# A change to a kernel

A Trainium2 kernel in raw Bass. Each change is traced through the code before it is run; then its result is given, and at the end why.

## The inputs

From the reference program:

~~~python
kernel_name = 'mk_prb_d1_jaxref_r4_b1caac'
_drawn_inputs = setup_inputs
def setup_inputs(seed: int=0):
    np.random.seed(seed)
    _w = jnp.asarray
    def _L0_attn_setup():
        import jax, jax.numpy as jnp
        import numpy as np
        H = 16
        G = 16
        R = 4
        WIN = 64
        NEG = -1000000000.0
        key = jax.random.key(seed)
        ks = jax.random.split(key, 9)
        dm, D = (256, 256 // H)
        s = 0.02
        return {'x': jax.random.normal(ks[0], (1, 512, dm), dtype=jnp.float32), 'Wq': jax.random.normal(ks[1], (dm, dm), dtype=jnp.float32) * s, 'Wk': jax.random.normal(ks[2], (dm, dm), dtype=jnp.float32) * s, 'Wv': jax.random.normal(ks[3], (dm, dm), dtype=jnp.float32) * s, 'Wo': jax.random.normal(ks[4], (dm, dm), dtype=jnp.float32) * s, 'Wck': jax.random.normal(ks[5], (G * D, D), dtype=jnp.float32) * s, 'Wcv': jax.random.normal(ks[6], (G * D, D), dtype=jnp.float32) * s, 'Wg': jax.random.normal(ks[7], (D, 3), dtype=jnp.float32) * s, 'bg': jnp.zeros((3,), dtype=jnp.float32)}
    _L0_attn_in = _L0_attn_setup()
    def _L0_ffn_setup():
        import jax, jax.numpy as jnp
        import numpy as np
        E = 8
        K = 2
        CAP_FACTOR = 1.0
        key = jax.random.key(seed)
        k0, k1, k2, k3 = jax.random.split(key, 4)
        B, S, M, H = (4, 512, 256, 1024)
        x = jax.random.normal(k0, (B, S, M), jnp.float32)
        wg = jax.random.normal(k1, (M, E), jnp.float32) * 0.02
        w1 = jax.random.normal(k2, (E, M, H), jnp.float32) * 0.02
        b1 = jnp.zeros((E, H), jnp.float32)
        w2 = jax.random.normal(k3, (E, H, M), jnp.float32) * 0.02
        b2 = jnp.zeros((E, M), jnp.float32)
        return {'x': x, 'wg': wg, 'w1': w1, 'b1': b1, 'w2': w2, 'b2': b2}
    _L0_ffn_in = _L0_ffn_setup()
    _d = {'L0_attn_x': _L0_attn_in['x'], 'L0_attn_Wq': _L0_attn_in['Wq'], 'L0_attn_Wk': _L0_attn_in['Wk'], 'L0_attn_Wv': _L0_attn_in['Wv'], 'L0_attn_Wo': _L0_attn_in['Wo'], 'L0_attn_Wck': _L0_attn_in['Wck'], 'L0_attn_Wcv': _L0_attn_in['Wcv'], 'L0_attn_Wg': _L0_attn_in['Wg'], 'L0_attn_bg': _L0_attn_in['bg'], 'L0_ffn_wg': _L0_ffn_in['wg'], 'L0_ffn_w1': _L0_ffn_in['w1'], 'L0_ffn_b1': _L0_ffn_in['b1'], 'L0_ffn_w2': _L0_ffn_in['w2'], 'L0_ffn_b2': _L0_ffn_in['b2']}
    _x0 = _d['L0_attn_x']
    _d['L0_attn_x'] = jax.random.normal(jax.random.fold_in(jax.random.key(seed), 1), (4, 2048, 256), dtype=_x0.dtype)
    del _x0
    return _d
def setup_inputs(seed=0):
    import zlib
    import numpy as np
    out = dict(_drawn_inputs(seed))
    spreads = {'L0_attn_bg': (0.0, 0.8), 'L0_ffn_b1': (0.0, 0.8), 'L0_ffn_b2': (0.0, 0.53)}
    factors = {'L0_attn_Wq': 8.0,
     'L0_attn_Wk': 8.0,
     'L0_attn_Wv': 6.656,
     'L0_attn_Wo': 6.631,
     'L0_attn_Wck': 8.0,
     'L0_attn_Wcv': 8.0,
     'L0_attn_Wg': 8.0,
     'L0_ffn_w1': 3.087}
    for name, (base, spread) in spreads.items():
        noise = np.random.default_rng([zlib.crc32(name.encode()), seed]).standard_normal(out[name].shape)
        drawn = base * np.exp(spread * noise) if base else spread * noise
        out[name] = jnp.asarray(drawn.astype(out[name].dtype))
    for name, factor in factors.items():
        out[name] = (out[name] * factor).astype(out[name].dtype)
    return out
~~~

## The kernel

This version passes the check below. Parts that the changes do not touch are left out, as marked.

~~~python
from contextlib import ExitStack
import concourse.bass as bass
from concourse import mybir
F32 = mybir.dt.float32
BF16 = mybir.dt.bfloat16
I32 = mybir.dt.int32
U32 = mybir.dt.uint32
ALU = mybir.AluOpType
ACT = mybir.ActivationFunctionType
AX = mybir.AxisListType
P = 128
B, T, DM = 4, 2048, 256
H, D = 16, 16
G = 16
NB = T // G
NT = T // P
CH = 512
# ... lines 18 to 53 left out
def step_plan(c, nxt, first=False):
# ... lines 55 to 61 left out
    ahead = ahead_of(nxt) if nxt is not None else []
    cost = {"scores": 430, "values": 900}
    room = sum(cost[b[0]] for b in base) - TAIL
    need, t = [], START
    for n_, (kind, r, kk) in enumerate(ahead):
# ... lines 67 to 71 left out
    for item in base:
        while done < len(ahead) and (need[done - RING] * scale if done >= RING else done * FIRST) <= pe:
            order.append(("ring",) + ahead[done])
# ... lines 75 to 78 left out
    order += [("ring",) + a for a in ahead[done:]]
# ... lines 80 to 91 left out
CONSUMER = {"scs": "A", "loc": "D", "S": "D", "maskT": "A", "out": "D"}
class Ring:
    def __init__(self):
        self.unit, self.freed, self.owners = 0, {"A": 0, "D": 0}, []
    def next(self, kind):
        before = self.owners[-RING] if len(self.owners) >= RING else None
        u = self.unit
        self.unit += 1
        self.freed[CONSUMER[kind]] += 1
        self.owners.append((CONSUMER[kind], self.freed[CONSUMER[kind]]))
# ... lines 102 to 109 left out
def ring_at_body():
    r = Ring()
    for kind, _, _ in PRO:
        r.next(kind)
    r.through([0])
    r.owners = [("D", r.freed["D"] - 1), ("A", r.freed["A"]), ("D", r.freed["D"])]
    return r
def ring_per_body():
    a, b = ring_at_body(), ring_at_body().through(range(1, 2 * NC + 1))
    return b.unit - a.unit, b.freed["A"] - a.freed["A"], b.freed["D"] - a.freed["D"]
RU, RA, RD = ring_per_body()
assert RU % RING == 0
UNITS_H = sum(units_of(c) for c in range(NC))
GROUPS_H = sum(c + 2 for c in range(NC))
def unit_before(ls):
    return sum(units_of(chunk_of(x)) for x in range(ls))
# ... lines 126 to 128 left out
def group_before(ls):
    return sum(chunk_of(x) + 2 for x in range(ls))
def land(eng, sem):
    eng.sem_inc(sem, 1)
def phase_a(nc, d, big):
    with ExitStack() as ctx:
        def sb(name, shape, dt=F32):
            return ctx.enter_context(nc.sbuf_tensor(name, shape, dt))
        def sem(name):
            return ctx.enter_context(nc.semaphore(name))
        bank = [ctx.enter_context(nc.psum_tensor(f"a_bank{i}", [P, CH], F32)) for i in range(8)]
        ident = sb("a_ident", [P, P])
        W = {n: sb(f"a_w{n}", [P, 2, DM]) for n in "qkv"}
        WCK = sb("a_wck", [P, G, P])
        WCV = sb("a_wcv", [P, G, P])
        WG = sb("a_wgate", [P, 3])
        WR = sb("a_wrouter", [P, 2, E])
        eps = sb("a_eps", [P, 1])
        xin = [sb(f"a_xin{i}", [P, 4, DM]) for i in range(2)]
        xn = [sb(f"a_xn{i}", [P, 4, DM]) for i in range(2)]
        xnT = [sb(f"a_xnT{i}", [P, 2, CH]) for i in range(2)]
        st = sb("a_st", [P, 4, 6])
        mv = sb("a_mv", [P, 4, 2])
        std = sb("a_std", [P, 4])
        rstd = sb("a_rstd", [P, 4])
        qT = sb("a_qT", [P, 2, CH])
        kT = sb("a_kT", [P, 2, T])
        vT = sb("a_vT", [P, 2, T])
        part = {n: [sb(f"a_{n}part{i}", [P, 3, 2, CH], BF16) for i in range(2)] for n in "qk"}
        rest = {n: sb(f"a_{n}rest", [P, 2, CH]) for n in "qk"}
        cpart = sb("a_cpart", [P, 3, 2, NB], BF16)
        crest = sb("a_crest", [P, 2, NB])
        vcT = sb("a_vcT", [P, 2, NB])
        const_in = sem("a_const_in")
        zeroed = sem("a_zeroed")
        x_in = [sem(f"a_x_in{i}") for i in range(2)]
        xn_out = [sem(f"a_xn_out{i}") for i in range(2)]
        part_out = [sem(f"a_part_out{i}") for i in range(2)]
        cpart_out = sem("a_cpart_out")
        stats1 = sem("a_stats1")
        stats = sem("a_stats")
        std_ok = sem("a_std_ok")
        rstd_ok = sem("a_rstd_ok")
        xn_ok = sem("a_xn_ok")
        ring_full = sem("a_ring_full")
        freed = {"A": sem("a_freed_act"), "D": sem("a_freed_dve")}
        proj = sem("a_proj")
        first_ok = sem("a_first_ok")
        rest_ok = sem("a_rest_ok")
        vT_ok = sem("a_vT_ok")
        second_ok = sem("a_second_ok")
# ... lines 180 to 195 stand in the diff
                "o (t p) m -> p (o t) m", p=P), xn[cc % 2][:, :, :]).then_inc(xn_out[cc % 2], 16)
        def store_parts(sp, b, cc):
            sp.wait_ge(third_ok, b * 18 + 4 * cc + 5)
            p = cc % 2
            for n, dst in (("q", "qp_d"), ("k", "kp_d")):
                for i in range(3):
                    sp.dma_start(d[dst][i, bass.ds(b * DM, DM), cc * CH:(cc + 1) * CH].rearrange(
                        "(f p) t -> p f t", p=P), part[n][p][:, i, :, :]).then_inc(part_out[p], 16)
        def d_v(b, cc, t2):
# ... lines 205 to 217 stand in the diff
        def _(sp):
            sp.dma_start(ident[:, :], d["ident_f"]).then_inc(const_in, 16)
            for n in "qkv":
                sp.dma_start(W[n][:, :, :], d["W" + n].rearrange("(k p) n -> p k n", p=P)).then_inc(const_in, 16)
            sp.dma_start(WR[:, :, :], d["wg"].rearrange("(k p) n -> p k n", p=P)).then_inc(const_in, 16)
            sp.wait_ge(zeroed, 2)
            for h in range(8):
                rows = slice(D * h, D * h + D)
# ... lines 226 to 248 stand in the diff
            sp.wait_ge(cpart_out, 48 + 48 * B)
        @blk.gpsimd
        def _(pool):
            for p in range(2):
                pool.sem_inc(xn_out[p], 16)
                pool.sem_inc(part_out[p], 96)
            pool.sem_inc(cpart_out, 48)
            pool.sem_inc(third_ok, 1)
            with pool.Fori(0, B) as b:
                for cc in range(4):
                    p = cc % 2
                    for m, (n, f) in enumerate((n, f) for n in "qk" for f in range(2)):
                        pool.wait_ge(rest_ok, b * 18 + 4 * cc + m + 2)
                        if m == 0:
                            pool.wait_ge(part_out[p], b * 192 + 96 * (cc // 2) + 96)
                        land(pool, landed["P"])
                        pool.tensor_copy(part[n][p][:, 1, f, :], rest[n][:, f, :]).then_inc(second_ok, 1)
                        pool.wait_ge(second_ok, b * 18 + 4 * cc + m + 1)
                        pool.tensor_tensor(part[n][p][:, 2, f, :], rest[n][:, f, :], part[n][p][:, 1, f, :],
                                           ALU.subtract).then_inc(third_ok, 1)
                for f in range(2):
                    pool.wait_ge(rest_ok, b * 18 + 18 + f)
                    if f == 0:
                        pool.wait_ge(cpart_out, b * 48 + 48)
                    land(pool, landed["P"])
                    pool.tensor_copy(cpart[:, 1, f, :], crest[:, f, :]).then_inc(second_ok, 1)
                    pool.wait_ge(second_ok, b * 18 + 17 + f)
                    pool.tensor_tensor(cpart[:, 2, f, :], crest[:, f, :], cpart[:, 1, f, :],
                                       ALU.subtract).then_inc(third_ok, 1)
        @blk.scalar
        def _(act):
# ... lines 280 to 293 stand in the diff
                        if n == "q":
                            act.copy(qT[:, f, :], full[:, :])
                        else:
                            act.copy(kT[:, f, cc * CH:(cc + 1) * CH], full[:, :])
# ... lines 298 to 310 stand in the diff
            dve.memset(WCV[:, :, :], 0.0).then_inc(zeroed, 1)
            dve.memset(eps[:, :], EPS).then_inc(zeroed, 1)
            dve.sem_inc(freed["D"], 2)
            dve.sem_inc(xn_ok, 2)
# ... lines 315 to 342 stand in the diff
                        dve.scalar_tensor_tensor(rest[n][:, f, :], bank[2 + m][:, :], 0.25 if n == "q" else 1.0,
                                                 part[n][p][:, 0, f, :], ALU.mult, ALU.subtract).then_inc(rest_ok, 1)
# ... lines 345 to 386 stand in the diff
                        else:
                            pe.wait_ge(vT_ok, b * 8 + 2 * cc + 1)
                        for k in range(2):
# ... lines 390 to 417 stand in the diff
                        for g in range(G):
# ... lines 419 to 429 stand in the diff
            return ctx.enter_context(nc.sbuf_tensor(name, shape, dt))
        def sem(name):
            return ctx.enter_context(nc.semaphore(name))
        TT = N // P
        pref = [ctx.enter_context(nc.psum_tensor(f"r_pref{k}", [P, TT, E], F32)) for k in range(2)]
        tot = [ctx.enter_context(nc.psum_tensor(f"r_tot{k}", [P, TT, E], F32)) for k in range(2)]
        bgt = sb("r_bg", [P, 3])
        iota8 = sb("r_iota8", [P, E])
        tri = sb("r_tri", [P, P], BF16)
        ones = sb("r_ones", [P, P], BF16)
        onesf = sb("r_onesf", [P, TT])
        tok2 = sb("r_tok2", [P, TT, 2])
        tokid = sb("r_tokid", [P, TT], I32)
        ga = sb("r_ga", [P, TT, 3])
        gm = sb("r_gm", [P, TT])
        top8 = sb("r_top8", [P, TT, 8])
        idx = sb("r_idx", [P, TT, 8], U32)
        idxf = sb("r_idxf", [P, TT, 2])
        ex = sb("r_ex", [P, TT])
        oh = sb("r_oh", [P, 2, TT, E], BF16)
        incl = sb("r_incl", [P, 2, E, TT])
        rank = sb("r_rank", [P, TT, E])
        pos = sb("r_pos", [P, TT, 2])
        ok = sb("r_ok", [P, TT, 2])
# ... lines 454 to 457 left out
        const_in = sem("r_const_in")
        seq = sem("r_seq")
# ... lines 460 to 470 left out
        landed = {e: sem(f"r_landed_{e}") for e in "PDT"}
        blk = ctx.enter_context(nc.Block())
        @blk.sync
        def _(sp):
            sp.dma_start(bgt[:, :], d["bg"].partition_broadcast(P)).then_inc(const_in, 16)
            sp.dma_start(iota8[:, :], d["iota8"]).then_inc(const_in, 16)
            sp.dma_start(tri[:, :], d["tri"]).then_inc(const_in, 16)
            sp.dma_start(tok2[:, :, :], d["tok2"]).then_inc(const_in, 16)
            sp.dma_start(tokid[:, :], d["tokid"]).then_inc(const_in, 16)
# ... lines 480 to 483 left out
        def _(pe):
# ... lines 485 to 490 left out
        def _(act):
# ... lines 492 to 496 left out
        def _(dve):
            n = [0]
            def chain(ins):
                n[0] += 1
                ins.then_inc(seq, 1)
                dve.wait_ge(seq, n[0])
            GL = big["GL"]
# ... lines 504 to 506 left out
            dve.wait_ge(const_in, 80)
            chain(dve.scalar_tensor_tensor(ga[:, :, :], GL[:, :, 0:3], 1.0 / H,
                                           bgt[:, :].unsqueeze(1).to_broadcast([P, TT, 3]), ALU.mult, ALU.add))
            chain(dve.tensor_reduce(gm[:, :], ga[:, :, :], AX.X, ALU.max))
            dve.tensor_tensor(ga[:, :, :], ga[:, :, :], gm[:, :].unsqueeze(2).to_broadcast([P, TT, 3]),
                              ALU.subtract).then_inc(gates_in, 1)
# ... lines 513 to 523 left out
            dve.tensor_tensor(ex[:, :], top8[:, :, 1], top8[:, :, 0], ALU.subtract).then_inc(diff_in, 1)
            dve.wait_ge(gates_exp, 1)
            chain(dve.tensor_reduce(gm[:, :], ga[:, :, :], AX.X, ALU.add))
            chain(dve.reciprocal(gm[:, :], gm[:, :]))
            chain(dve.tensor_tensor(ga[:, :, :], ga[:, :, :], gm[:, :].unsqueeze(2).to_broadcast([P, TT, 3]), ALU.mult))
            chain(dve.memset(ga[0:G, :, :].rearrange("p (b t) g -> p b t g", b=B)[:, :, 0, 0:1], 0.0))
            for b in range(B):
                for j, br in enumerate((1, 0, 2)):
                    i = dve.tensor_copy(big["gates"][:, b * H:(b + 1) * H, :, j],
                                        ga[:, b * NT:(b + 1) * NT, br].unsqueeze(1).to_broadcast([P, H, NT]))
# ... lines 534 to 536 left out
            chain(dve.reciprocal(big["gk"][:, :, 0], gm[:, :]))
            chain(dve.tensor_tensor(big["gk"][:, :, 1], ex[:, :], big["gk"][:, :, 0], ALU.mult))
            dve.wait_ge(counted, 1)
            for k in range(2):
                for e in range(E):
                    i = dve.tensor_tensor_scan(out=incl[:, k, e, :], data0=onesf[:, :], data1=tot[k][:, :, e],
                                               initial=incl[:, 0, e, TT - 1:TT] if k else 0.0,
                                               op0=ALU.mult, op1=ALU.add)
                chain(i)
            for k in range(2):
                chain(dve.tensor_tensor(rank[:, :, :], incl[:, k, :, :].rearrange("p e t -> p t e"), pref[k][:, :, :], ALU.add))
                chain(dve.tensor_tensor(rank[:, :, :], rank[:, :, :], tot[k][:, :, :], ALU.subtract))
                chain(dve.tensor_tensor(rank[:, :, :], rank[:, :, :], oh[:, k, :, :], ALU.mult))
                chain(dve.tensor_reduce(pos[:, :, k], rank[:, :, :], AX.X, ALU.add))
            chain(dve.tensor_scalar(ok[:, :, :], pos[:, :, :], float(CAP), None, ALU.is_lt))
            chain(dve.tensor_tensor(big["gk"][:, :, :], big["gk"][:, :, :], ok[:, :, :], ALU.mult))
            chain(dve.tensor_scalar(pos[:, :, :], pos[:, :, :], float(CAP - 1), None, ALU.min))
            chain(dve.scalar_tensor_tensor(pos[:, :, :], idxf[:, :, :], float(CAP), pos[:, :, :], ALU.mult, ALU.add))
            chain(dve.tensor_copy(big["slot"][:, :, :], pos[:, :, :]))
            chain(dve.tensor_tensor(sc[:, :, :], pos[:, :, :], tok2[:, :, :], ALU.subtract))
            chain(dve.tensor_tensor(sc[:, :, :], sc[:, :, :], ok[:, :, :], ALU.mult))
            chain(dve.tensor_tensor(sc[:, :, :], sc[:, :, :], tok2[:, :, :], ALU.add))
            dve.tensor_copy(big["scat"][:, :, :], sc[:, :, :]).then_inc(slots, 1)
        @blk.gpsimd
        def _(pool):
            pool.wait_ge(slots, 1)
            pool.wait_ge(tab_zero, 16)
            with pool.Fori(0, TT // 8) as i:
                for p in range(2):
                    pool.tensor_copy(si[p][:, :, :], big["scat"][:, bass.ds(i * 8 + 4 * p, 4), :]).then_inc(si_ok, 1)
                    pool.tensor_copy(ti[p][:, :], tokid[:, bass.ds(i * 8 + 4 * p, 4)]).then_inc(si_ok, 1)
# ... lines 568 to 576 left out
def phase_b(nc, d, big):
    with ExitStack() as ctx:
        def sb(name, shape, dt=F32):
            return ctx.enter_context(nc.sbuf_tensor(name, shape, dt))
        def sem(name):
            return ctx.enter_context(nc.semaphore(name))
# ... lines 583 to 588 left out
        V, gates = big["V"], big["gates"]
# ... lines 590 to 610 left out
        ident = sb("b_ident", [P, P], BF16)
# ... lines 612 to 624 left out
        const_in = sem("b_const_in")
# ... lines 626 to 628 left out
        ring_full = sem("b_ring_full")
        freed = {"A": sem("b_freed_act"), "D": sem("b_freed_dve")}
# ... lines 631 to 661 left out
        landed = {e: sem(f"b_landed_{e}") for e in "PDT"}
        blk = ctx.enter_context(nc.Block())
        @blk.sync
        def _(sp):
            for n, t in consts:
                sp.dma_start(t[:], d[n]).then_inc(const_in, 16)
            for p in range(2):
                sp.dma_start(K[p][QK:ROWS, :], d["k_ones"]).then_inc(const_in, 16)
                sp.dma_start(KW[p][QK:ROWS, :], d["kw_ones"]).then_inc(const_in, 16)
            def load(head, p):
                for r, (a, b) in enumerate(((0, 0), (0, 1), (0, 2), (1, 0), (1, 1), (2, 0))):
                    rows = slice(D * r, D * r + D)
                    sp.dma_start(Q[p][rows, :], d["qp_d"][a, bass.ds(head * D, D), :]).then_inc(kq_in[p], 16)
                    sp.dma_start(K[p][rows, :], d["kp_d"][b, bass.ds(head * D, D), :]).then_inc(kq_in[p], 16)
                    sp.dma_start(KW[p][rows, :], d["kp_d"][b, bass.ds(head * D, D), 0:T]).then_inc(kq_in[p], 16)
# ... lines 677 to 686 left out
        def _(pe):
            def form_ring(kind, r, kk, c, p, mpar, u, before, n, first_load=None):
                out = ring[u % RING]
                if before is not None:
                    who, k = before
                    pe.wait_ge(freed[who], (n["ra"] if who == "A" else n["rd"]) + k)
# ... lines 693 to 736 left out
                i.then_inc(ring_full, 1)
# ... lines 738 to 744 left out
            def scores(c, u, slot, at_once, p, par, unit):
                pe.wait_ge(exp_ok, unit + (SLOTS if at_once else 1))
# ... lines 747 to 785 left out
            def step(n, ls, last):
# ... lines 787 to 792 left out
                for it in step_plan(c, nxt, ls == 0):
                    if it[0] == "ring":
                        _, kind, r, kk = it
# ... lines 796 to 820 left out
            pe.wait_ge(const_in, consts_total)
            pe.wait_ge(filled, 1)
            pe.sem_inc(pv_ok, 2)
# ... lines 824 to 840 left out
        def _(act):
            def ring_unit(kind, c, p, par, u, n, step):
                act.wait_ge(ring_full, n["ru"] + u + 1)
                out = ring[u % RING]
                if kind == "scs":
                    act.wait_ge(rep_ok, step + 1)
                    act.copy(scs[par][:, :, 4:4 + 32 * (c + 1)],
                             out[:, :].rearrange("p (t n) -> p t n", t=4)[:, :, 0:32 * (c + 1)]).then_inc(freed["A"], 1)
                else:
                    nb = 32 * (c + 1)
                    act.copy(maskT[par][0:nb, :], out[0:nb, :].bitcast(BF16)[:, 0:CH]).then_inc(freed["A"], 1)
            def max_rows(c, p, step):
                act.wait_ge(maxrow_full, step + 1)
                act.copy(Q[p][QK:ROWS, c * CH:(c + 1) * CH], accB[QK:ROWS, :]).then_inc(maxrow_ok, 1)
            def step(n, ls, last):
# ... lines 856 to 860 left out
                for it in step_plan(c, nxt, ls == 0):
                    if it[0] == "ring":
                        u, _ = rg.next(it[1])
# ... lines 864 to 867 left out
                    elif it[0] == "scores":
# ... lines 869 to 871 left out
                        act.wait_ge(s_full, n["unit"] + u0 + u + 1)
                        if u % 4 == 0:
                            act.wait_ge(pv_ok, n["group"] + g0 + g + 1)
                        at = (u % 4) * CH
                        act.activation(PR[(g0 + g) % 2][:, at:at + w], S[slot_of(ls, u)[0]][:, 0:w], ACT.Exp).then_inc(exp_ok, 1)
                act.wait_ge(pv_ok, n["group"] + g0 + c + 2 + 2)
                act.copy(accB_s[par][:, :], accB[0:64, :]).then_inc(accB_ok, 1)
            act.sem_inc(exp_ok, SLOTS)
            act.sem_inc(accB_ok, 1)
            act.sem_inc(maxrow_ok, 1)
            rg = Ring()
            n0 = body_starts(0)
            for kind, r, kk in PRO:
                u, _ = rg.next(kind)
# ... lines 886 to 897 left out
        def _(dve):
            def reduce_unit(kind, r, kk, c, par, u, n):
                dve.wait_ge(ring_full, n["ru"] + u + 1)
                out = ring[u % RING]
                if kind == "loc":
                    dve.tensor_reduce(mx[par][:, 2 * r:2 * r + 2, 2], out[:, 0:2 * LW].rearrange("p (t n) -> p t n", t=2),
                                      AX.X, ALU.max).then_inc(freed["D"], 1)
                else:
                    w = CH if kk < c else P * (r + 1)
                    dve.tensor_reduce(bm[par][:, r, 32 * kk:32 * kk + w // G],
                                      out[:, 0:w].rearrange("p (n g) -> p n g", g=G), AX.X, ALU.max).then_inc(freed["D"], 1)
            def choose(c, par, step, head, scs_count):
                nb = 32 * (c + 1)
                dve.wait_ge(freed["A"], scs_count)
# ... lines 912 to 930 left out
            def maxima(c, par, step, reduced):
                dve.wait_ge(selm_ok, step + 1)
                dve.wait_ge(freed["D"], reduced)
# ... lines 934 to 942 left out
                dve.tensor_scalar(parts[:, :, :, 0], mx[par][:, :, :], -1.0, None, ALU.mult).then_inc(mp1_ok, 1)
                dve.wait_ge(mp1_ok, step + 1)
                dve.scalar_tensor_tensor(mr[par][:, :, :], mx[par][:, :, :], -1.0, parts[:, :, :, 0], ALU.mult,
                                         ALU.subtract).then_inc(mr1_ok, 1)
# ... lines 947 to 949 left out
                dve.tensor_tensor(parts[:, :, :, 2], mr[par][:, :, :], parts[:, :, :, 1], ALU.subtract).then_inc(mp_ok, 1)
            def results(c, hp, par, u, n, s):
                dve.wait_ge(ring_full, n["ru"] + u + 1)
                ov = ring[u % RING][:, :].rearrange("p (t n) -> p t n", t=4)[:, :, 0:96].rearrange("p t (b e) -> p t b e", b=3)
                dve.reciprocal(rden[:, :, :], ov[:, :, :, D]).then_inc(rden_ok, 1)
                dve.wait_ge(rden_ok, s + 1)
                dve.tensor_tensor(wgt[:, :, :].unsqueeze(1), rden[:, :, :].unsqueeze(1),
                                  gates[:, bass.ds(n["head"] + hp, 1), 4 * c:4 * c + 4, :], ALU.mult).then_inc(wgt_ok, 1)
                dve.wait_ge(wgt_ok, s + 1)
                dve.wait_ge(att_ok, s + 1)
                dve.tensor_tensor(tmp[par][:, :, :, :], ov[:, :, :, 0:D],
                                  wgt[:, :, :].unsqueeze(3).to_broadcast([P, 4, 3, D]), ALU.mult).then_inc(freed["D"], 1)
            def step(n, ls, last):
# ... lines 963 to 967 left out
                for it in step_plan(c, nxt, ls == 0):
                    if it[0] == "ring":
                        _, kind, r, kk = it
                        u, _ = rg.next(kind)
# ... lines 972 to 992 left out
            dve.sem_inc(rep_ok, 2)
            dve.sem_inc(accS_ok, 1)
            dve.wait_ge(const_in, consts_total)
            rg = Ring()
            n0 = body_starts(0)
            for kind, r, kk in PRO:
                u, _ = rg.next(kind)
# ... lines 1000 to 1014 left out
            u, _ = rg.next("out")
            results(chunk_of(2 * NC - 1), 1, 1, u, body_starts(BH // 2 - 1), BH * NC - 1)
        @blk.gpsimd
        def _(pool):
            def values_of(head, p):
                land(pool, landed["P"])
                pool.tensor_copy(VH[p][:, :, 0:D].unsqueeze(1), V[:, bass.ds(head, 1), :, :]).then_inc(vh_ok, 1)
            def masks(c, par, step):
# ... lines 1023 to 1025 left out
                pool.tensor_scalar(selm[par][:, :, 0:nb], rep[par][:, :, 4:4 + nb], 1.0e38, NEG, ALU.is_lt,
                                   ALU.mult).then_inc(selm_ok, 1)
            def sum_up(ls, n):
                c, hp, par, s = chunk_of(ls), ls // NC, ls % 2, n["step"] + ls
                pool.wait_ge(freed["D"], n["rd"] + rg.freed["D"])
# ... lines 1031 to 1052 left out
            pool.sem_inc(att_ok, 2)
# ... lines 1054 to 1069 left out
def phase_c(nc, d):
    with ExitStack() as ctx:
        def two(name, shape, dt=F32):
            return [ctx.enter_context(nc.sbuf_tensor(f"c_{name}{i}", shape, dt)) for i in range(2)]
        def sem(name):
            return ctx.enter_context(nc.semaphore(name))
        bank = [ctx.enter_context(nc.psum_tensor(f"c_bank{i}", [P, CH], F32)) for i in range(8)]
        ident = ctx.enter_context(nc.sbuf_tensor("c_ident", [P, P], F32))
# ... lines 1078 to 1083 left out
        xT = two("xT", [P, 2, CH])
# ... lines 1085 to 1089 left out
        x_in = [sem(f"c_x_in{i}") for i in range(2)]
# ... lines 1091 to 1097 left out
        landed = {e: sem(f"c_landed_{e}") for e in "PDT"}
        blk = ctx.enter_context(nc.Block())
        @blk.sync
        def _(sp):
            sp.dma_start(ident[:, :], d["ident_f"]).then_inc(ident_in, 16)
            def load(e, p):
                sp.dma_start(w1[p][:, :, :].unsqueeze(1), d["w1"][bass.ds(e, 1)].rearrange("e (k p) n -> p e k n", p=P)).then_inc(w_in[p], 16)
                sp.dma_start(w2[p][:, :, :].unsqueeze(1), d["w2"][bass.ds(e, 1)].rearrange("e (k p) n -> p e k n", p=P)).then_inc(w_in[p], 16)
                sp.dma_start(b1[p][:, :].unsqueeze(1), d["b1"][bass.ds(e, 1)].rearrange("e (k p) -> p e k", p=P),
                             allow_slow_non_contiguous=True).then_inc(w_in[p], 16)
                sp.dma_start(b2[p][:, :], d["b2"][bass.ds(e, 1)].to_broadcast([P, DM])).then_inc(w_in[p], 16)
                sp.dma_start(ids[p][:, :], d["tab_d"][bass.ds(e * CAP, CAP), :].rearrange("(p t) o -> p (t o)", p=P)).then_inc(w_in[p], 16)
# ... lines 1110 to 1126 left out
        def _(pool):
# ... lines 1128 to 1142 left out
        def _(pe):
# ... lines 1144 to 1176 left out
        def _(act):
            act.sem_inc(h_ok, 4)
            act.sem_inc(xT0_ok, 1)
            with act.Fori(0, E // 2) as i:
                for p in range(2):
                    for cc in range(4):
# ... lines 1183 to 1186 left out
                        for j in range(NM8):
                            act.wait_ge(h_full, i * 64 + 8 * k + j + 1)
                            act.activation(hT[k % 2][:, j, :], bank[2 + j % 4][:, :], ACT.Relu,
                                           bias=b1[p][:, j:j + 1]).then_inc(h_ok, 1)
        @blk.vector
        def _(dve):
# ... lines 1193 to 1207 left out
def phase_d(nc, d, big):
    with ExitStack() as ctx:
        def two(name, shape, dt=F32):
            return [ctx.enter_context(nc.sbuf_tensor(f"d_{name}{i}", shape, dt)) for i in range(2)]
        def sem(name):
            return ctx.enter_context(nc.semaphore(name))
        bank = [ctx.enter_context(nc.psum_tensor(f"d_bank{i}", [P, CH], F32)) for i in range(4)]
        ident = ctx.enter_context(nc.sbuf_tensor("d_ident", [P, P], F32))
# ... lines 1216 to 1223 left out
        const_in = sem("d_const_in")
        x_in = [sem(f"d_x_in{i}") for i in range(2)]
# ... lines 1226 to 1235 left out
        landed = {e: sem(f"d_landed_{e}") for e in "PDT"}
        blk = ctx.enter_context(nc.Block())
        @blk.sync
        def _(sp):
# ... lines 1240 to 1255 left out
        def _(pool):
# ... lines 1257 to 1271 left out
        def _(pe):
# ... lines 1273 to 1296 left out
        def _(act):
# ... lines 1298 to 1306 left out
        def _(dve):
# ... lines 1308 to 1332 left out
def build(nc, d, upto="D"):
    TT = N // P
    with ExitStack() as ctx:
        def sb(name, shape, dt=F32):
            return ctx.enter_context(nc.sbuf_tensor(name, shape, dt))
        big = {
            "V": sb("V", [P, BH, TP, D]),
# ... lines 1340 to 1364 left out
    before = mask((np.arange(WIN)[None, :] + P - p) > WIN)
# ... lines 1366 to 1424 left out
~~~

## The check

Each version is built for the chip and then run in the instruction-level simulator with its race detector on. The run must end, and the outputs must be finite and agree with the reference within bounds. A version can fail by a data race, a semaphore race, a deadlock, NaN or inf, wrong values, a read of memory that it has not written, or a refusal by the build. The simulator fills memory that was never written with NaN and refuses most reads of bytes that still belong to an earlier tile. The race detector takes semaphore waits and drains, with what follows from them, as order. Queue order serves between TensorE's matmuls and transposes, except in the row-tile case below; on another engine it does not order a compute instruction's write after an earlier compute instruction's read, whatever the distance. It also counts as data races, when nothing orders them, two engines on one PSUM bank and 32-partition quadrant, reads included; two matmuls from different row tiles of one tiling mode into one bank and quadrant; and two Pool instructions in which different Q7 cores both read or both write the same 16 partitions, the cores being counted from each operand's start partition. A wait on an engine's compute instruction covers its earlier compute instructions. Most reads of SBUF or PSUM bytes last written under another tensor's name are refused, padding included.

## Change 1, to the kernel above

~~~diff
--- before.py
+++ after.py
@@ -180,16 +180,23 @@
         third_ok = sem("a_third_ok")
         c1_ok = sem("a_c1_ok")
         vcT_ok = sem("a_vcT_ok")
-        per_chunk = [("xT0", "A"), ("xT1", "D"), ("gr", "D"), ("vt0", "A"), ("vt1", "D")]
-        seq = per_chunk * 4 + [("kcvc", "D"), ("vcT", "D")]
-        UB, AB, DB = len(seq), sum(s[1] == "A" for s in seq), sum(s[1] == "D" for s in seq)
-        names = [s[0] for s in seq]
-        def unit(cc, name):
-            return 5 * cc + names.index(name)
-        def freed_upto(u, who):
-            if u >= 0:
-                return sum(s[1] == who for s in seq[:u + 1])
-            return -sum(s[1] == who for s in seq[UB + u + 1:])
+        owner = {"xT0": "A", "xT1": "D", "gr": "D", "vt0": "A", "vt1": "D", "kcvc": "D", "vcT": "D"}
+        def units(last):
+            out = []
+            for cc in range(4):
+                if not (last and cc == 3):
+                    out += [("xT0", cc + 1), ("xT1", cc + 1)]
+                out += [("gr", cc), ("vt0", cc), ("vt1", cc)]
+            return out + [("kcvc", 0), ("vcT", 0)]
+        UB = len(units(False))
+        AB = sum(owner[n] == "A" for n, _ in units(False))
+        DB = UB - AB
+        def full_count(b, name, cc, last):
+            return b * UB + 2 + units(last).index((name, cc)) + 1
+        def ring_bank(name, cc, last):
+            return bank[units(last).index((name, cc)) % 2]
+        def freed_count(b, who, upto, last):
+            return b * (AB if who == "A" else DB) + 3 + sum(owner[n] == who for n, _ in units(last)[:upto])
         def store_xn(sp, b, cc):
             sp.wait_ge(xn_ok, b * 4 + cc + 3)
             sp.dma_start(d["xn_d"][bass.ds(b, 1), cc * CH:(cc + 1) * CH, :].rearrange(
@@ -205,13 +212,6 @@
             return big["V"][:, bass.ds(b * H, H), 4 * cc + 2 * t2:4 * cc + 2 * t2 + 2, :].rearrange("p h t e -> p t h e")
         def put_v(copy, dst, src):
             return copy(dst, src[:, :].rearrange("p (t h e) -> p t h e", t=2, h=H))
-        def dve_last(dve, i, b):
-            i.then_inc(rest_ok, 1)
-            dve.wait_ge(rest_ok, b * 18 + 19)
-            dve.sem_inc(freed["D"], 1)
-            dve.wait_ge(ring_full, b * UB + UB)
-            dve.tensor_copy(big["V"][:, bass.ds(b * H, H), NT, :],
-                            bank[1][:, 0:DM].rearrange("p (h e) -> p h e", h=H)).then_inc(freed["D"], 1)
         landed = {e: sem(f"a_landed_{e}") for e in "PDT"}
         blk = ctx.enter_context(nc.Block())
         @blk.sync
@@ -226,23 +226,26 @@
                 sp.dma_start(WG[rows, :], d["Wg"]).then_inc(const_in, 16)
                 sp.dma_start(WCK[rows, :, rows], d["Wck"].rearrange("(g d) o -> d g o", d=D)).then_inc(const_in, 16)
                 sp.dma_start(WCV[rows, :, rows], d["Wcv"].rearrange("(g d) o -> d g o", d=D)).then_inc(const_in, 16)
-            with sp.Fori(0, B) as b:
+            def load(b, cc):
+                sp.dma_start(xin[cc % 2][:, :, :], d["x"][bass.ds(b + cc // 4, 1), cc % 4 * CH:(cc % 4 + 1) * CH, :].rearrange(
+                    "o (t p) m -> p (o t) m", p=P)).then_inc(x_in[cc % 2], 16)
+            def batch(b, last):
                 for cc in range(4):
-                    p = cc % 2
-                    sp.wait_ge(xn_ok, b * 4 + cc + 1)
-                    sp.dma_start(xin[p][:, :, :], d["x"][bass.ds(b, 1), cc * CH:(cc + 1) * CH, :].rearrange(
-                        "o (t p) m -> p (o t) m", p=P)).then_inc(x_in[p], 16)
+                    store_xn(sp, b, cc)
+                    if not (last and cc >= 2):
+                        load(b, cc + 2)
                     if cc >= 1:
-                        store_xn(sp, b, cc - 1)
-                    if cc >= 2:
-                        store_parts(sp, b, cc - 2)
-                store_xn(sp, b, 3)
-                store_parts(sp, b, 2)
+                        store_parts(sp, b, cc - 1)
                 store_parts(sp, b, 3)
                 sp.wait_ge(third_ok, b * 18 + 19)
                 for i in range(3):
                     sp.dma_start(d["kp_d"][i, bass.ds(b * DM, DM), T:TK].rearrange("(f p) t -> p f t", p=P),
                                  cpart[:, i, :, :]).then_inc(cpart_out, 16)
+            load(0, 0)
+            load(0, 1)
+            with sp.Fori(0, B - 1) as b:
+                batch(b, False)
+            batch(B - 1, True)
             for p in range(2):
                 sp.wait_ge(xn_out[p], 16 + 16 * 2 * B)
                 sp.wait_ge(part_out[p], 96 + 96 * 2 * B)
@@ -280,14 +283,16 @@
             act.sem_inc(freed["A"], 2)
             act.sem_inc(std_ok, 1)
             act.wait_ge(zeroed, 3)
-            with act.Fori(0, B) as b:
+            def deviation(k):
+                act.wait_ge(stats, k + 1)
+                act.wait_ge(rstd_ok, k + 1)
+                act.activation(std[:, :], mv[:, :, 1], ACT.Sqrt, bias=eps[:, :]).then_inc(std_ok, 1)
+            def batch(b, last):
                 for cc in range(4):
                     p = cc % 2
-                    act.wait_ge(stats, b * 4 + cc + 1)
-                    act.wait_ge(rstd_ok, b * 4 + cc + 1)
-                    act.activation(std[:, :], mv[:, :, 1], ACT.Sqrt, bias=eps[:, :]).then_inc(std_ok, 1)
-                    act.wait_ge(ring_full, b * UB + unit(cc, "xT0") + 1)
-                    act.copy(xnT[p][:, 0, :], bank[unit(cc, "xT0") % 2][:, :]).then_inc(freed["A"], 1)
+                    ahead = not (last and cc == 3)
+                    if ahead:
+                        deviation(b * 4 + cc + 1)
                     for m, (n, f) in enumerate((n, f) for n in "qk" for f in range(2)):
                         act.wait_ge(proj, b * 24 + 6 * cc + m + 1)
                         full = bank[2 + m]
@@ -298,13 +303,22 @@
                         act.wait_ge(part_out[p], b * 192 + 96 * (cc // 2) + 96)
                         act.activation(part[n][p][:, 0, f, :], full[:, :], ACT.Copy,
                                        scale=0.25 if n == "q" else 1.0).then_inc(first_ok, 1)
-                    act.wait_ge(ring_full, b * UB + unit(cc, "vt0") + 1)
-                    put_v(act.copy, d_v(b, cc, 0), bank[unit(cc, "vt0") % 2]).then_inc(freed["A"], 1)
-                act.wait_ge(ring_full, b * UB + UB - 1)
+                    if ahead:
+                        act.wait_ge(ring_full, full_count(b, "xT0", cc + 1, last))
+                        act.copy(xnT[1 - p][:, 0, :], ring_bank("xT0", cc + 1, last)[:, :]).then_inc(freed["A"], 1)
+                    act.wait_ge(ring_full, full_count(b, "vt0", cc, last))
+                    put_v(act.copy, d_v(b, cc, 0), ring_bank("vt0", cc, last)).then_inc(freed["A"], 1)
+                act.wait_ge(ring_full, full_count(b, "kcvc", 0, last))
                 act.wait_ge(cpart_out, b * 48 + 48)
                 act.wait_ge(vcT_ok, b + 1)
                 for f in range(2):
                     act.copy(cpart[:, 0, f, :], bank[0][:, f * NB:(f + 1) * NB]).then_inc(first_ok, 1)
+            deviation(0)
+            act.wait_ge(ring_full, 1)
+            act.copy(xnT[0][:, 0, :], bank[0][:, :]).then_inc(freed["A"], 1)
+            with act.Fori(0, B - 1) as b:
+                batch(b, False)
+            batch(B - 1, True)
         @blk.vector
         def _(dve):
             dve.memset(WCK[:, :, :], 0.0).then_inc(zeroed, 1)
@@ -315,28 +329,31 @@
             dve.sem_inc(rstd_ok, 1)
             dve.sem_inc(rest_ok, 1)
             dve.sem_inc(vT_ok, 1)
-            with dve.Fori(0, B) as b:
+            def normalise(b, cc):
+                k, p = b * 4 + cc, cc % 2
+                dve.wait_ge(x_in[p], b * 32 + 16 * (cc // 2) + 16)
+                dve.wait_ge(std_ok, k + 1)
+                for t in range(4):
+                    dve.bn_stats(st[:, t, :], xin[p][:, t, :]).then_inc(stats1, 1)
+                dve.wait_ge(stats1, k * 4 + 4)
+                land(dve, landed["D"])
+                for t in range(4):
+                    i = dve.bn_aggr(mv[:, t, :], st[:, t, :])
+                i.then_inc(stats, 1)
+                dve.wait_ge(std_ok, k + 2)
+                dve.reciprocal(rstd[:, :], std[:, :]).then_inc(rstd_ok, 1)
+                dve.wait_ge(rstd_ok, k + 2)
+                dve.wait_ge(xn_out[p], b * 32 + 16 * (cc // 2) + 16)
+                for t in range(4):
+                    i = dve.tensor_scalar(xn[p][:, t, :], xin[p][:, t, :], mv[:, t, 0:1], rstd[:, t:t + 1],
+                                          ALU.subtract, ALU.mult)
+                i.then_inc(xn_ok, 1)
+            def batch(b, last):
                 for cc in range(4):
                     p = cc % 2
-                    dve.wait_ge(x_in[p], b * 32 + 16 * (cc // 2) + 16)
-                    dve.wait_ge(std_ok, b * 4 + cc + 1)
-                    for t in range(4):
-                        dve.bn_stats(st[:, t, :], xin[p][:, t, :]).then_inc(stats1, 1)
-                    dve.wait_ge(stats1, b * 16 + 4 * cc + 4)
-                    land(dve, landed["D"])
-                    for t in range(4):
-                        i = dve.bn_aggr(mv[:, t, :], st[:, t, :])
-                    i.then_inc(stats, 1)
-                    dve.wait_ge(std_ok, b * 4 + cc + 2)
-                    dve.reciprocal(rstd[:, :], std[:, :]).then_inc(rstd_ok, 1)
-                    dve.wait_ge(rstd_ok, b * 4 + cc + 2)
-                    dve.wait_ge(xn_out[p], b * 32 + 16 * (cc // 2) + 16)
-                    for t in range(4):
-                        i = dve.tensor_scalar(xn[p][:, t, :], xin[p][:, t, :], mv[:, t, 0:1], rstd[:, t:t + 1],
-                                              ALU.subtract, ALU.mult)
-                    i.then_inc(xn_ok, 1)
-                    dve.wait_ge(ring_full, b * UB + unit(cc, "xT1") + 1)
-                    dve.tensor_copy(xnT[p][:, 1, :], bank[unit(cc, "xT1") % 2][:, :]).then_inc(freed["D"], 1)
+                    ahead = not (last and cc == 3)
+                    if ahead:
+                        normalise(b, cc + 1)
                     for m, (n, f) in enumerate((n, f) for n in "qk" for f in range(2)):
                         dve.wait_ge(first_ok, b * 18 + 4 * cc + m + 1)
                         dve.wait_ge(third_ok, b * 18 + 4 * cc + 1)
@@ -345,42 +362,53 @@
                     for f in range(2):
                         dve.wait_ge(proj, b * 24 + 6 * cc + 5 + f)
                         dve.tensor_copy(vT[:, f, cc * CH:(cc + 1) * CH], bank[6 + f][:, :]).then_inc(vT_ok, 1)
-                    dve.wait_ge(ring_full, b * UB + unit(cc, "gr") + 1)
+                    if ahead:
+                        dve.wait_ge(ring_full, full_count(b, "xT1", cc + 1, last))
+                        dve.tensor_copy(xnT[1 - p][:, 1, :], ring_bank("xT1", cc + 1, last)[:, :]).then_inc(freed["D"], 1)
+                    dve.wait_ge(ring_full, full_count(b, "gr", cc, last))
                     dve.tensor_copy(big["GL"][:, bass.ds(b * NT + 4 * cc, 4), :],
-                                    bank[unit(cc, "gr") % 2][:, 0:4 * 11].rearrange("p (t e) -> p t e", t=4)
+                                    ring_bank("gr", cc, last)[:, 0:4 * 11].rearrange("p (t e) -> p t e", t=4)
                                     ).then_inc(freed["D"], 1)
-                    dve.wait_ge(ring_full, b * UB + unit(cc, "vt1") + 1)
-                    put_v(dve.tensor_copy, d_v(b, cc, 1), bank[unit(cc, "vt1") % 2]).then_inc(freed["D"], 1)
-                dve.wait_ge(ring_full, b * UB + UB - 1)
+                    dve.wait_ge(ring_full, full_count(b, "vt1", cc, last))
+                    put_v(dve.tensor_copy, d_v(b, cc, 1), ring_bank("vt1", cc, last)).then_inc(freed["D"], 1)
+                dve.wait_ge(ring_full, full_count(b, "kcvc", 0, last))
                 dve.tensor_copy(vcT[:, :, :], bank[0][:, 2 * NB:4 * NB].rearrange("p (f n) -> p f n", f=2)).then_inc(vcT_ok, 1)
                 for f in range(2):
                     dve.wait_ge(first_ok, b * 18 + 18)
                     dve.wait_ge(third_ok, b * 18 + 17)
-                    i = dve.tensor_tensor(crest[:, f, :], bank[0][:, f * NB:(f + 1) * NB], cpart[:, 0, f, :], ALU.subtract)
-                    if f == 0:
-                        i.then_inc(rest_ok, 1)
-                dve_last(dve, i, b)
+                    dve.tensor_tensor(crest[:, f, :], bank[0][:, f * NB:(f + 1) * NB], cpart[:, 0, f, :],
+                                      ALU.subtract).then_inc(rest_ok, 1)
+                dve.wait_ge(rest_ok, b * 18 + 19)
+                dve.sem_inc(freed["D"], 1)
+                dve.wait_ge(ring_full, full_count(b, "vcT", 0, last))
+                dve.tensor_copy(big["V"][:, bass.ds(b * H, H), NT, :],
+                                bank[1][:, 0:DM].rearrange("p (h e) -> p h e", h=H)).then_inc(freed["D"], 1)
+            normalise(0, 0)
+            dve.wait_ge(ring_full, 2)
+            dve.tensor_copy(xnT[0][:, 1, :], bank[1][:, :]).then_inc(freed["D"], 1)
+            with dve.Fori(0, B - 1) as b:
+                batch(b, False)
+            batch(B - 1, True)
         @blk.tensor
         def _(pe):
-            def ring_wait(b, u):
-                if u - 2 >= 0:
-                    who = seq[u - 2][1]
+            def ring_wait(b, name, cc, last):
+                u = units(last).index((name, cc))
+                if u >= 2:
+                    who = owner[units(last)[u - 2][0]]
+                    pe.wait_ge(freed[who], freed_count(b, who, u - 1, last))
                 else:
-                    who = seq[UB + u - 2][1]
-                pe.wait_ge(freed[who], b * (AB if who == "A" else DB) + 2 + freed_upto(u - 2, who))
-            pe.wait_ge(const_in, 16 * 29)
-            with pe.Fori(0, B) as b:
+                    pe.wait_ge(freed["D"], freed_count(b, "D", 0, last) + u - 1)
+            def transpose_xn(cc, f, out):
+                for t in range(4):
+                    i = pe.transpose(out[:, t * P:(t + 1) * P], xn[cc % 2][:, t, f * P:(f + 1) * P], ident[:, :])
+                i.then_inc(ring_full, 1)
+            def batch(b, last):
                 for cc in range(4):
                     p = cc % 2
-                    pe.wait_ge(xn_ok, b * 4 + cc + 3)
-                    for f in range(2):
-                        u = unit(cc, f"xT{f}")
-                        ring_wait(b, u)
-                        for t in range(4):
-                            i = pe.transpose(bank[u % 2][:, t * P:(t + 1) * P], xn[p][:, t, f * P:(f + 1) * P], ident[:, :])
-                        i.then_inc(ring_full, 1)
-                    pe.wait_ge(freed["A"], b * AB + 2 + freed_upto(unit(cc, "xT0"), "A"))
-                    pe.wait_ge(freed["D"], b * DB + 2 + freed_upto(unit(cc, "xT1"), "D"))
+                    ahead = not (last and cc == 3)
+                    at = units(last).index(("xT1", cc)) + 1 if cc else 0
+                    pe.wait_ge(freed["A"], freed_count(b, "A", at, last))
+                    pe.wait_ge(freed["D"], freed_count(b, "D", at, last))
                     for m, (n, f) in enumerate((n, f) for n in "qkv" for f in range(2)):
                         if m < 4:
                             pe.wait_ge(rest_ok, b * 18 + (4 * cc + m - 3 if cc else 0) + 1)
@@ -390,28 +418,33 @@
                             i = pe.matmul(bank[2 + m][:, :], W[n][:, k, f * P:(f + 1) * P], xnT[p][:, k, :],
                                           start=(k == 0), stop=(k == 1))
                         i.then_inc(proj, 1)
-                    u = unit(cc, "gr")
-                    ring_wait(b, u)
+                    if ahead:
+                        pe.wait_ge(xn_ok, b * 4 + cc + 4)
+                        for f in range(2):
+                            ring_wait(b, f"xT{f}", cc + 1, last)
+                            transpose_xn(cc + 1, f, ring_bank(f"xT{f}", cc + 1, last))
+                    ring_wait(b, "gr", cc, last)
+                    out = ring_bank("gr", cc, last)
                     pe.wait_ge(first_ok, b * 18 + 4 * cc + 2)
                     for t in range(4):
                         for f in range(2):
-                            pe.matmul(bank[u % 2][:, 11 * t:11 * t + 3], qT[:, f, t * P:(t + 1) * P], WG[:, :],
+                            pe.matmul(out[:, 11 * t:11 * t + 3], qT[:, f, t * P:(t + 1) * P], WG[:, :],
                                       start=(f == 0 and t == 0), stop=(f == 1), skip_group_check=True)
                         for k in range(2):
-                            i = pe.matmul(bank[u % 2][:, 11 * t + 3:11 * t + 11], xnT[p][:, k, t * P:(t + 1) * P],
+                            i = pe.matmul(out[:, 11 * t + 3:11 * t + 11], xnT[p][:, k, t * P:(t + 1) * P],
                                           WR[:, k, :], start=False, stop=(k == 1), skip_group_check=True)
                     i.then_inc(ring_full, 1)
                     pe.wait_ge(vT_ok, b * 8 + 2 * cc + 3)
                     for t2 in range(2):
-                        u = unit(cc, f"vt{t2}")
-                        ring_wait(b, u)
+                        ring_wait(b, f"vt{t2}", cc, last)
+                        out = ring_bank(f"vt{t2}", cc, last)
                         for t in range(2):
                             for f in range(2):
-                                i = pe.transpose(bank[u % 2][:, t * DM + f * P:t * DM + (f + 1) * P],
+                                i = pe.transpose(out[:, t * DM + f * P:t * DM + (f + 1) * P],
                                                  vT[:, f, cc * CH + (2 * t2 + t) * P:cc * CH + (2 * t2 + t + 1) * P],
                                                  ident[:, :])
                         i.then_inc(ring_full, 1)
-                ring_wait(b, UB - 2)
+                ring_wait(b, "kcvc", 0, last)
                 for w, (src, wt) in enumerate(((kT, WCK), (vT, WCV))):
                     for f in range(2):
                         v = src[:, f, :].rearrange("p (n g) -> p g n", g=G)
@@ -419,11 +452,18 @@
                             i = pe.matmul(bank[0][:, (2 * w + f) * NB:(2 * w + f + 1) * NB], wt[:, g, :], v[:, g, :],
                                           start=(g == 0 and w == 0 and f == 0), stop=(g == G - 1), skip_group_check=True)
                 i.then_inc(ring_full, 1)
-                ring_wait(b, UB - 1)
+                ring_wait(b, "vcT", 0, last)
                 pe.wait_ge(vcT_ok, b + 1)
                 for f in range(2):
                     i = pe.transpose(bank[1][:, f * P:(f + 1) * P], vcT[:, f, :], ident[:, :])
                 i.then_inc(ring_full, 1)
+            pe.wait_ge(const_in, 16 * 29)
+            pe.wait_ge(xn_ok, 3)
+            for f in range(2):
+                transpose_xn(0, f, bank[f])
+            with pe.Fori(0, B - 1) as b:
+                batch(b, False)
+            batch(B - 1, True)
 def phase_r(nc, d, big):
     with ExitStack() as ctx:
         def sb(name, shape, dt=F32):
~~~

### Trace

1. Diff, in order.
   - Unit list: `per_chunk/seq/unit/freed_upto` become `owner`, `units(last)`, `full_count`, `ring_bank`, `freed_count` (banks 0/1; `ring_full`, `freed`).
   - `dve_last` removed, its text inlined at the end of the DVE batch.
   - SP: loads run two chunks ahead (`xin`, `x_in`, `xn_ok`), `store_parts` runs one chunk behind, and the loop covers B-1 batches plus a peeled one.
   - ACT: `deviation` runs a chunk ahead; the `xnT[1-p]` half 0 copy comes after the q/k parts.
   - DVE: `normalise(cc+1)` opens each chunk; the `xnT[1-p]` half 1 copy comes after vT.
   - PE: transposes of chunk cc+1 follow the projections of cc; `ring_wait` is rewritten; a prologue transposes into banks 0 and 1.

2. Unit numbering. The non-last list is xT0(1),xT1(1),gr0,vt0_0,vt1_0 | 5..9 | 10..14 | xT0(4)=15,xT1(4)=16,gr3=17,vt0=18,vt1=19,kcvc=20,vcT=21. So UB=22, AB=8, DB=14. The last list drops two: gr3=15, vt0=16, vt1=17, kcvc=18, vcT=19. Parity gives kcvc bank 0 and vcT bank 1 in both lists, which is what the hard-coded `bank[0]` and `bank[1]` need. PE issues xT, gr, vt0, vt1 in that order, each with one `ring_full` increment, after two in the prologue. `full_count = 22b+2+idx+1` therefore agrees: xT0(1) of b=0 is 3, vcT of b=0 is 24, xT0(1) of b=1 is 25.

3. Freed counts. `sem_inc` gives 2 each and the prologue copies one each, so A=3, D=3 before batch 0. Per batch ACT adds 4 xT0 + 4 vt0 = 8; DVE adds 4+4+4 plus the kcvc `sem_inc` and vcT = 14. Each engine frees in unit order: ACT xT0 then vt0; DVE xT1, gr, vt1. `ring_wait` at u=5 (bank 1) asks A for units 0..3: 3+2=5, reached by vt0_0, the last user of bank 1. At u=20 it asks A >= 8b+11, vt0_3. Last batch, u=15: unit 13 is vt0_2, bank 1, A. u=18: unit 16 is vt0_3, A >= 24+3+7=34, exactly what ACT reaches.

4. Is u<2 right, since in b=0 bank 0 was last read by ACT, while the wait names D? u=0 asks D >= 14b+2 and u=1 D >= 14b+3. For b>0 the bank 0 user is kcvc, count 14b+2. For b=0 the projections before it wait `freed_count(b, "A", 0)` = 3, the prologue copy by ACT. PE issues the transposes after that wait, so bank 0 is free.

5. Projection waits. cc=1: at=2, A 4 and D 4, reached by xT0(1), xT1(1). cc=2: at=7, A 3+3=6, D 3+4=7, reached by xT0(2), xT1(2). cc=3 in the last batch still finds ("xT1",3). cc=0 of b=1: A 11, D 17, all of batch 0 including xT(4). Correct data in `xnT[0]`.

6. Can an early `xnT[1-p]` copy overwrite what PE still reads? Its old readers are proj and gr of cc-1. PE order is gr(cc-1), vt(cc-1), proj(cc), xT(cc+1), and both copies wait for the `ring_full` of xT(cc+1). A wait on that PE instruction covers the earlier reads. The same holds at cc=3, which writes `xnT[0]` after gr2.

7. Statistics. `normalise(k)` waits std_ok >= k+1 (ACT has read the old mv; starting value 1), then ACT `deviation(k)` waits stats >= k+1 and rstd_ok >= k+1, then std_ok becomes k+2, then the reciprocal. Running k=0: 1,1,1 then std_ok 2, rstd_ok 2, xn_ok 3. k=4 comes from `normalise(b,4)`: x_in[0] >= 32b+48, the third load of that buffer counted from batch b. Correct.

8. DVE's own write after read on `mv` and `rstd`: tensor_scalar(k) reads, bn_aggr(k+1) writes `mv` and reciprocal(k+1) writes `rstd`. Between them DVE always waits for `ring_full` of xT1 of the same chunk, and PE waited xn_ok = k+3 before it. In the prologue the wait is `ring_full` 2. `st` is covered by std_ok, behind stats. `xn[p]` is rewritten two chunks on, after the `ring_full` wait for the transposes that read it and after the `xn_out` wait for the store. Ordered.

9. SP. `load(0,0)` and `load(0,1)` have no wait, and those buffers have no earlier user. `load(b,cc+2)` comes after `store_xn`'s wait xn_ok >= 4b+cc+3, the last read of `xin` for that chunk; x_in of the earlier load was consumed, so increments do not mix. At cc=2,3 it reads batch b+1, at most 3 inside the loop; the peeled batch skips them. Final totals: 8 stores per `xn_out` semaphore (4 batches, 2 each) meet 16+16*2*B.

10. Do the queues block each other? SP at cc=1 waits normalise(1), DVE's first work in batch chunk 0, whose load is preissued. normalise(2) needs load 2 and store 0, both from SP cc=0. ACT at cc=2 needs part stores of 0, issued at SP cc=1; at cc=3 those of 1, issued at SP cc=2 after xn of 2. Next batch, normalise(5) needs load 5, issued before `store_parts(b,2)`. No cycle.
    Within a chunk: ACT deviation(cc+1) needs DVE stats, which need only the load and the earlier deviation; parts need only proj; PE xT(cc+1) needs units freed in chunk cc-1; gr waits for xT0 freed by ACT, which follows parts only; vt0 waits for xT1 freed by DVE after vT. All advance. The last chunk skips every `ahead` piece on all three engines alike.

11. qT, kT, vT. qT of cc+1 is written after proj(cc+1), which PE issues after gr(cc). gr waits first_ok 4cc+2, after both qT copies. kcvc waits for ACT vt0_3, after the kT copies, and PE has already passed vT_ok. The inlined tail keeps both rest_ok increments (18 per batch), the wait at 18b+19, the `sem_inc` and the vcT copy.

12. PSUM banks: ACT reads one ring bank while PE writes or DVE reads the other. On kcvc's bank 0, ACT waits vcT_ok and DVE then waits first_ok 18b+18, so they alternate. The Trainium skill's PSUM page counts read against read on one bank and quadrant as a collision; these waits keep them apart. No new tensor is allocated.

13. Weighing: no fault found. The riskiest new access is the b=0 transpose into bank 0 under a D wait, closed by the `freed["A"]` >= 3 wait ahead of the projections. Next is the early `xnT[1-p]` copy, closed by `full_count` of xT(cc+1). Arithmetic is unchanged, so values should agree. The forecast is a pass.

Verdict before the run: it passes the check (chance of passing: 92 in 100).

### Result

The version passed the check.

## Why change 1 passed

A near version deadlocked:

~~~text
DeadlockException: Deadlock detected!
simulate(): machine quiescent with 5 timeline(s) still parked — deadlock:
  Core 0: DVE waits for SP, SP waits for PL, PL waits for DVE.
  The program has branches, so an instruction said to be still to come may never run.
  Core 0: DVE is stuck at I-1062 (EventSemaphore, just before kernel.py:334): a_x_in0 (Sem102) is 32 and must be >= 48. SP I-96 (DMACopy, kernel.py:233) adds 16 on each pass of its loop, and SP is stuck in that loop at I-9705; 1 more instruction would add to it.
[cut]
~~~

From that version to this one:

~~~diff
--- before.py
+++ after.py
@@ -227,16 +227,14 @@
                 sp.dma_start(WCK[rows, :, rows], d["Wck"].rearrange("(g d) o -> d g o", d=D)).then_inc(const_in, 16)
                 sp.dma_start(WCV[rows, :, rows], d["Wcv"].rearrange("(g d) o -> d g o", d=D)).then_inc(const_in, 16)
-            with sp.Fori(0, B) as b:
+            def load(b, cc):
+                sp.dma_start(xin[cc % 2][:, :, :], d["x"][bass.ds(b + cc // 4, 1), cc % 4 * CH:(cc % 4 + 1) * CH, :].rearrange(
+                    "o (t p) m -> p (o t) m", p=P)).then_inc(x_in[cc % 2], 16)
+            def batch(b, last):
                 for cc in range(4):
-                    p = cc % 2
-                    sp.wait_ge(xn_ok, b * 4 + cc + 1)
-                    sp.dma_start(xin[p][:, :, :], d["x"][bass.ds(b, 1), cc * CH:(cc + 1) * CH, :].rearrange(
-                        "o (t p) m -> p (o t) m", p=P)).then_inc(x_in[p], 16)
+                    store_xn(sp, b, cc)
+                    if not (last and cc >= 2):
+                        load(b, cc + 2)
                     if cc >= 1:
-                        store_xn(sp, b, cc - 1)
-                    if cc >= 2:
-                        store_parts(sp, b, cc - 2)
-                store_xn(sp, b, 3)
-                store_parts(sp, b, 2)
+                        store_parts(sp, b, cc - 1)
                 store_parts(sp, b, 3)
                 sp.wait_ge(third_ok, b * 18 + 19)
@@ -244,4 +242,9 @@
                     sp.dma_start(d["kp_d"][i, bass.ds(b * DM, DM), T:TK].rearrange("(f p) t -> p f t", p=P),
                                  cpart[:, i, :, :]).then_inc(cpart_out, 16)
+            load(0, 0)
+            load(0, 1)
+            with sp.Fori(0, B - 1) as b:
+                batch(b, False)
+            batch(B - 1, True)
             for p in range(2):
                 sp.wait_ge(xn_out[p], 16 + 16 * 2 * B)
~~~

The place most likely to break was the batch boundary. In chunk 3, `normalise(b, cc + 1)` runs before DVE computes that chunk's `rest`. It waits on `x_in[0]` for 32b+48, the load of the next batch's chunk 0. SP now issues that load at cc=2, through `load(b, cc + 2)`. That is ahead of `store_parts(sp, b, 3)` and of the wait `third_ok` >= 18b+19, both of which need DVE's chunk 3 work.

The near version kept SP's old loop, in which the next batch's first load followed both. In batch 0 only chunks 0 and 2 had been loaded into `xin[0]`, giving 32. The message says "a_x_in0 (Sem102) is 32 and must be >= 48" and names the cycle: DVE waits for SP, SP for PL, PL for DVE. SP's parked wait is not decoded. It is likely the one in `store_parts(sp, b, 3)`, `third_ok` >= 17, which Pool reaches only after DVE's chunk 3 `rest_ok`.

In the kernel before the change the same SP loop was safe. DVE reached the next batch's `x_in` wait only after finishing this batch's `rest`.

The deciding rule comes from the code: each queue runs in order, so a load must not stand behind a wait that needs work its own consumer does only after taking that load.

The trace in hindsight. The forecast was right. Steps 9 and 10 decided it. Step 9 places the load two chunks ahead, reaching batch b+1 at cc=2 and 3. Step 10 looks for a cycle between queues. Step 10 tests load 5, "issued before `store_parts(b,2)`", but does not walk load 4 against DVE's chunk 3 work, which is the pair that deadlocked nearby. Step 7 does recount that wait as 32b+48. The closing step ranks other accesses as riskiest. The result settles the boundary doubt and the bank 0 reuse of step 4 for the simulator only; a chip run is not run.

To carry over. When a consumer is moved a chunk ahead across a batch boundary, find where its load stands in the issuing queue, and check that no wait in front of it needs work the consumer does only afterwards.
